# A change to a kernel

A Trainium2 kernel in raw Bass. Each change is traced through the code before it is run; then its result is given, and at the end why.

## The inputs

From the reference program:

~~~python
kernel_name = 'mk_flamingo_gated_d4_seqx_r8_6b99dd'
~~~

The reference program's inputs, by name, type and shape:

~~~text
x: float32 [8, 256, 128]
ctx_1024: float32 [8, 512, 128]
itok_BxS_8_8191: int32 [8, 256]
itok_BxS2_1_8191: int32 [8, 512]
mask_BxSxS2_if1: int32 [8, 256, 512]
mask_SxS2_bk0: bool [256, 512]
mask_BxS2_bk1: bool [8, 512]
g_xattn: float32 [4]
g_ffn: float32 [4]
L0_xattn_Wq: float32 [128, 128]
L0_xattn_bq: float32 [128]
L0_xattn_Wk: float32 [128, 128]
L0_xattn_bk: float32 [128]
L0_xattn_Wv: float32 [128, 128]
L0_xattn_bv: float32 [128]
L0_xattn_Wo: float32 [128, 128]
L0_xattn_bo: float32 [128]
L0_ffn_Wg: float32 [128, 8]
L0_ffn_W1: float32 [8, 128, 512]
L0_ffn_b1: float32 [8, 512]
L0_ffn_W2: float32 [8, 512, 128]
L0_ffn_b2: float32 [8, 128]
L1_xattn_w_query: float32 [128, 16, 64]
L1_xattn_b_query: float32 [16, 1, 64]
L1_xattn_w_value: float32 [128, 16, 64]
L1_xattn_b_value: float32 [16, 1, 64]
L1_xattn_w_key: float32 [128, 16, 64]
L1_xattn_b_key: float32 [16, 1, 64]
L1_xattn_w_projection: float32 [16, 128, 64]
L1_xattn_b_projection: float32 [1, 128]
L1_ffn_rhs: float32 [128, 128]
L2_xattn_W_q: float32 [128, 128]
L2_xattn_W_k: float32 [128, 128]
L2_xattn_W_v: float32 [128, 128]
L2_xattn_W_o: float32 [128, 128]
L2_ffn_router_W: float32 [128, 15]
L2_ffn_router_b: float32 [15]
L2_ffn_sW1: float32 [128, 128]
L2_ffn_sb1: float32 [128]
L2_ffn_sW2: float32 [128, 128]
L2_ffn_sb2: float32 [128]
L2_ffn_eW1: float32 [15, 128, 128]
L2_ffn_eb1: float32 [15, 128]
L2_ffn_eW2: float32 [15, 128, 128]
L2_ffn_eb2: float32 [15, 128]
L3_xattn_Wq: float32 [128, 128]
L3_xattn_bq: float32 [128]
L3_xattn_Wk: float32 [128, 128]
L3_xattn_bk: float32 [128]
L3_xattn_Wv: float32 [128, 128]
L3_xattn_bv: float32 [128]
L3_xattn_Wo: float32 [128, 128]
L3_xattn_bo: float32 [128]
L3_ffn_weight: float32 [128, 128]
L3_ffn_bias: float32 [128]
~~~

## The kernel

This version passes the check below. Parts that the changes do not touch are left out, as marked.

~~~python
from contextlib import ExitStack
import numpy as np
import concourse.bass as bass
from concourse import mybir
P = 128
B, S, S2, D = 8, 256, 512, 128
NTILE = B * S // P
QT = S // P
KT = S2 // P
CHUNK = 512
NCHUNK = B * S // CHUNK
HEADS = 16
# ... lines 13 to 31 left out
    def sb(self, name, shape, dt=F32):
        return self.stack.enter_context(self.nc.sbuf_tensor(f"{self.name}_{name}", shape, dt))
    def ps(self, name, shape, dt=F32):
        return self.stack.enter_context(self.nc.psum_tensor(f"{self.name}_{name}", shape, dt))
    def sem(self, name):
        handle = self.nc.alloc_semaphore(f"{self.name}_{name}")
        Phase.used.append(handle)
        return handle
# ... lines 40 to 50 left out
def load_phase(nc, io, res):
    with Phase(nc, "load") as ph:
        loaded, gates_in, gates_done = ph.sem("loaded"), ph.sem("gates_in"), ph.sem("gates_done")
        ones_done, cast_done = ph.sem("ones_done"), ph.sem("cast_done")
        raw_gates = ph.sb("raw_gates", [P, 8])
        res.qkv_in, res.ctx_in = ph.sem("qkv_in"), [ph.sem(f"ctx_in{i}") for i in range(CTX_LOADS)]
# ... lines 57 to 105 left out
    for _ in range(n):
# ... lines 107 to 115 left out
def norm_phase(nc, io, res, name, transposed=True, router=None):
# ... lines 117 to 197 left out
def layer0_attention(nc, io, res):
    scale = 1.0 / float(np.sqrt(L0_E))
# ... lines 200 to 204 left out
def attend_layer0(nc, io, res, outer, O, scale):
# ... lines 206 to 210 left out
    rows = L0_GROUPS * L0_HEADS
# ... lines 212 to 214 left out
    with Phase(nc, "a0a") as ph:
        first = ph.sb("first", [P, NTILE, 6 * rows])
# ... lines 217 to 248 left out
        res.stores = [(s, 96) for s in k_stored] + [(s, 16) for s in wk_stored + wv_stored]
# ... lines 250 to 263 left out
        with ph.block() as block:
            @block.gpsimd
            def _(pool):
# ... lines 267 to 269 left out
                def subtract(t, b):
# ... lines 271 to 273 left out
                def weighted(t, b):
# ... lines 275 to 318 left out
            def _(pe):
# ... lines 320 to 343 left out
                def bias(out, at, n):
# ... lines 345 to 514 left out
def project_out(nc, io, res, ph, O, wo_name, bo_name, gate, constants):
    wo = ph.sb("wo", [P, D])
# ... lines 517 to 592 left out
    def __init__(self, ph, io, res, E, top_k, w_name, b_name, constants=None):
        self.constants = constants
        self.io, self.res, self.E, self.top_k, self.w_name, self.b_name = io, res, E, top_k, w_name, b_name
# ... lines 596 to 605 left out
        self.w_in, self.logits, self.biased, self.topped, self.shifted, self.exped, self.summed, self.inverted, self.normed = (
            ph.sem(n) for n in ("router_in", "logits", "biased", "topped", "shifted", "exped", "summed", "inverted", "normed"))
# ... lines 608 to 657 left out
class LateValues:
    def __init__(self, ph, res, chunks, banks=None):
        self.res, self.chunks = res, chunks
# ... lines 661 to 681 left out
    def finish(self, sp):
# ... lines 683 to 708 left out
    first, pair, inv = ph.sb("first", [P, E]), ph.sb("pair", [P, NTILE]), ph.sb("inv", [P, NTILE])
# ... lines 710 to 829 left out
def queued_experts(nc, io, res, xn_dram, y_dram, weight, token, target):
# ... lines 831 to 834 left out
    with Phase(nc, "f0e") as ph:
# ... lines 836 to 853 left out
        weighted, added, zeroed, stats_done, aggr_done = ph.sem("weighted"), ph.sem("added"), ph.sem("zeroed"), ph.sem("stats_done"), ph.sem("aggr_done")
        with ph.block() as block:
            @block.sync
            def _(sp):
# ... lines 858 to 871 left out
                for c in range(NCHUNK):
                    rows = y_dram[2 * c * CHUNK:2 * (c + 1) * CHUNK]
# ... lines 874 to 964 left out
class SharedRouter(Router):
# ... lines 966 to 968 left out
        self.mask = ph.sb("mask", [P, NTILE, 15])
# ... lines 970 to 973 left out
    def vector(self, dve):
        super().vector(dve)
        mask, onehot, step = self.mask, self.onehot, self.step
# ... lines 977 to 1000 left out
def layer2_experts(nc, io, res):
    E = L2_EXPERTS
    LEAD, H_RING, B2_TURN = 3, 3, 6
    with Phase(nc, "f2") as outer:
# ... lines 1005 to 1007 left out
        with Phase(nc, "f2e") as ph:
# ... lines 1009 to 1018 left out
            with ph.block() as block:
                @block.tensor
                def _(pe):
                    def hide(e, c):
# ... lines 1023 to 1027 left out
                        pe.matmul(psH[n % H_RING][:], w1[:, e, :], res.xnT[:, c * CHUNK:(c + 1) * CHUNK], start=True, stop=True).then_inc(hidden, 1)
# ... lines 1029 to 1064 left out
                def _(act):
                    def hide(e):
                        if e == 0:
                            act.wait_ge(weights_in[0], 64)
                        for c in range(NCHUNK):
# ... lines 1070 to 1073 left out
                            act.activation(hT[e % (LEAD + 1)][:, c * CHUNK:(c + 1) * CHUNK], psH[n % H_RING][:], ACT.Relu, bias=b1[:, e:e + 1]).then_inc(acted, 1)
# ... lines 1075 to 1106 left out
HEAD_E = D // HEADS
PAIRS = HEADS // 2
COMBOS = ((0, 0), (0, 1), (0, 2), (1, 0), (1, 1), (2, 0))
HEAD_ROWS = len(COMBOS) * HEAD_E
GROUP_ROWS = 64
RUNS = ((0, 3), (3, 5), (5, 6))
N_COPIES = 6
RING = 3
V_COLS = 32
SLOT = HEAD_E + 1
QUAD = 4
QUADS = HEADS // QUAD
HALF = HEADS // 2
class LayerTwo:
    name, weights, keys, q_bias = "a2", "L2", 0, False
    scale = 1.0 / float(np.sqrt(HEAD_E))
    gate, sink, slopes = 2, 1.0, True
class LayerThree:
    name, weights, keys, q_bias = "a3", "L3", 1, True
    scale = float(D) ** -0.5
    gate, sink, slopes = 3, 0.0, False
def max_place(h, t):
    return (h // HALF * HALF + h % 2 * (HALF // 2) + h % HALF // 2) * QT + t
class NarrowBuffers:
    def __init__(self, nc, ph):
        self.k_op = [ph.sb(f"k_op{i}", [P, PAIRS, S2], BF16) for i in range(RING)]
        self.q_op = [ph.sb(f"q_op{i}", [P, PAIRS, S], BF16) for i in range(RING)]
        self.values = [ph.sb(f"values{i}", [P, KT, HEADS, V_COLS]) for i in range(RING)]
        self.wq, self.wv, self.wo = ([ph.sb(f"{n}{i}", [P, D]) for i in range(2)] for n in ("wq", "wv", "wo"))
        self.bq, self.bv, self.bo = ph.sb("bq", [P, 1]), ph.sb("bv", [P, 1]), ph.sb("bo", [1, D])
        self.pos_scr = nc.dram_tensor("pos_parts", [B, 3, S2], BF16).ap()
    def load_keys(self, sp, ks, u, r, sem):
        one = bass.ds(u, 1)
        for j in range(2):
            for first, end in RUNS:
                rows_j = slice(j * GROUP_ROWS + first * HEAD_E, j * GROUP_ROWS + end * HEAD_E)
                sp.dma_start(self.k_op[r][rows_j].rearrange("p t k -> p (t k)"),
                             ks[one, j, 0:end - first].rearrange("o c e t k -> (o c e) (t k)")).then_inc(sem, 16)
    def load_positions(self, sp, u, r, sem):
        for j, a in ((j, a) for j in range(2) for a in range(3)):
            at = j * GROUP_ROWS + HEAD_ROWS + 3 * a
            sp.dma_start(self.k_op[r][at:at + 3], self.pos_scr[bass.ds(u, 1)].rearrange("o c k -> (o c) k").unsqueeze(1).to_broadcast([3, PAIRS, S2])).then_inc(sem, 16)
# ... lines 1149 to 1151 left out
class NarrowConstants:
# ... lines 1153 to 1161 left out
    def sync(self, sp, io):
# ... lines 1163 to 1174 left out
        for r in range(RING):
            for j in range(2):
                at = j * GROUP_ROWS + HEAD_ROWS
                sp.dma_start(nb.q_op[r][at:at + 9], self.slopes_b[:, j * PAIRS:(j + 1) * PAIRS, :]).then_inc(self.placed, 16)
# ... lines 1179 to 1187 left out
    def vector(self, dve):
        p0, p1, p2 = (self.pos_parts[:, k, :] for k in range(3))
        cut = self.pos_cut
# ... lines 1191 to 1193 left out
        dve.tensor_copy(p0, self.posf[:]).then_inc(cut, 1)
        dve.wait_ge(cut, 2)
        dve.tensor_tensor(self.posr[:], self.posf[:], p0, ALU.subtract).then_inc(cut, 1)
# ... lines 1197 to 1199 left out
        dve.tensor_tensor(p2, self.posr[:], p1, ALU.subtract).then_inc(cut, 1)
# ... lines 1201 to 1239 left out
        pool.tensor_copy(nb.pad[:], self.pad_i[:]).then_inc(self.mask_done, 1)
        pool.wait_ge(self.mask_done, RING + 4)
def narrow_attention(nc, io, res, cfg):
    rows = HEAD_ROWS + (9 if cfg.slopes else 0)
    with Phase(nc, cfg.name) as ph:
# ... lines 1245 to 1252 stand in the diff
        madd = [ph.sb(f"madd{i}", [P, QT, S2], BF16) for i in range(RING)]
        maddT = [ph.sb(f"maddT{i}", [P, KT, S], BF16) for i in range(RING)]
        mx = [ph.sb(f"mx{i}", [P, HEADS * QT]) for i in range(RING)]
        max_rest = ph.sb("max_rest", [HALF * QT, P])
        max_parts = [ph.sb(f"max_parts{i}", [HALF * QT, 3, P], BF16) for i in range(2)]
        probs = ph.sb("probs", [P, 2 * QUAD, KT, S])
        OT = ph.sb("OT", [P, 2, S])
        den, rec = ph.sb("den", [P, 4, 4, 2]), ph.sb("rec", [P, 4, 4, 2])
        A = ph.sb("A", [P, QT, D])
        AT = ph.sb("AT", [P, S])
        junk = [ph.sb(f"junk{i}", [P, S2], BF16) for i in range(2)]
        carrier = [ph.sb(f"carrier{i}", [P, 1]) for i in range(2)]
        if cfg.slopes:
            mask_i = [ph.sb(f"mask{i}", [P, QT, S2], I32) for i in range(RING)]
# ... lines 1267 to 1270 left out
        psM = [ph.ps(f"psM{i}", [P, S2]) for i in range(2)]
        psE = [ph.ps(f"psE{i}", [P, 2, 2, S]) for i in range(2)]
        psO = ph.ps("psO", [P, 2, S])
        psX = ph.ps("psX", [P, CHUNK])
        stats_done, aggr_done = ph.sem("stats_done"), ph.sem("aggr_done")
        n_keys = 2 * len(RUNS) + 6 * cfg.slopes
        n_loads = n_keys + 2 * N_COPIES + 1
        biased, split = ph.sem("biased"), ph.sem("split")
        query_made, bias_scaled, bias_made, row_done = (ph.sem(n) for n in ("query_made", "bias_scaled", "bias_made", "row_done"))
        mask_in = [ph.sem(f"mask_in{i}") for i in range(RING)]
        loaded = [ph.sem(f"loaded{i}") for i in range(RING)]
# ... lines 1282 to 1296 stand in the diff
            if eng is nc.tensor:
                for v in range(2, B):
                    step(v, v % RING, v // RING, inner=True)
            else:
                with eng.Fori(0, (B - 2) // RING) as i:
# ... lines 1302 to 1307 stand in the diff
                def load_masks(u, r):
                    if cfg.slopes:
                        one = bass.ds(u, 1)
                        sp.dma_start(mask_i[r][:], io["mask"][one].rearrange("o (t p) k -> p (o t) k", p=P)).then_inc(mask_in[r], 16)
                        sp.dma_start(maskT_i[r][:], io["maskT"][one].rearrange("o (t p) q -> p (o t) q", p=P)).then_inc(mask_in[r], 16)
                def load_keys(u, r):
                    if u > 0:
                        nb.load_keys(sp, ks, u, r, loaded[r])
                        if cfg.slopes:
# ... lines 1317 to 1340 stand in the diff
                maxima(0, 0, 0)
                maxima(0, 0, 1)
                for v in range(2, B):
                    r = v % RING
                    sp.wait_ge(exped, (v - 2) * HEADS + 1)
                    load_masks(v, r)
                    load_keys(v, r)
                    load_queries(v, r)
# ... lines 1349 to 1353 left out
            def _(pool):
                def masks(u, r, turn, first):
                    if cfg.slopes:
                        pool.wait_ge(mask_in[r], 32 * (turn + 1))
                    if not first:
                        pool.wait_ge(exped, (u - RING + 1) * HEADS)
                    if cfg.slopes:
                        pool.tensor_scalar(madd[r][:], mask_i[r][:], 0.0, -BIG, ALU.is_equal, ALU.mult).then_inc(masked, 1)
                        pool.tensor_scalar(maddT[r][:], maskT_i[r][:], 0.0, -BIG, ALU.is_equal, ALU.mult).then_inc(masked, 1)
                    else:
                        pool.tensor_copy(padT_now[r][:], padT[:, bass.ds(u, 1), :].rearrange("p o k -> p (o k)")).then_inc(pad_taken, 1)
                        pool.tensor_tensor(madd[r][:], tri[:], pad[:, bass.ds(u, 1), :].to_broadcast([P, QT, S2]), ALU.mult).then_inc(pad_mixed, 1)
                        pool.wait_ge(pad_mixed, u + 1)
                        pool.tensor_scalar(madd[r][:], madd[r][:], BIG, None, ALU.subtract).then_inc(masked, 1)
                        pool.wait_ge(pad_taken, u + 1)
# ... lines 1369 to 1381 stand in the diff
                    if n >= 2:
                        pe.wait_ge(biased, n - 1)
                    pe.matmul(psM[n % 2][:], wq[:], res.xnT[:, n * CHUNK:(n + 1) * CHUNK], start=True, stop=True).then_inc(query_made, 1)
# ... lines 1385 to 1390 stand in the diff
                        for g in range(2):
                            n = t * 2 + g
                            last = pe.transpose(psX[:, n * P:(n + 1) * P], OT[:, g, t * P:(t + 1) * P], res.ident[:])
                    last.then_inc(out_turned, 1)
                def turn_back(u):
                    pe.wait_ge(normed, 2 * u + 2)
                    for t in range(QT):
                        last = pe.transpose(psX[:, t * P:(t + 1) * P], A[:, t, :], res.ident[:])
                    last.then_inc(back_turned, 1)
                def project(u):
# ... lines 1401 to 1411 stand in the diff
                    if not (first and n < 2):
                        pe.wait_ge(max_read, v * HEADS * QT + n - 1)
                    group = slice(j * GROUP_ROWS, j * GROUP_ROWS + rows)
# ... lines 1415 to 1425 stand in the diff
                        at = (s % 2 * 2 + k) * P
                        for j in range(2):
                            group = slice(j * GROUP_ROWS, j * GROUP_ROWS + rows + 3)
                            pe.matmul(psE[s % 2][:, j, k, :], k_op[r][group, s // 2, at:at + P], q_op[r][group, s // 2, :],
                                      start=(k == 0), stop=False, skip_group_check=True)
                def mask(r, s, j, row_group, last):
                    group = slice(row_group * GROUP_ROWS, (row_group + 1) * GROUP_ROWS)
                    return pe.matmul(psE[s % 2][:, j, :, :], res.identb[group, :], maddT[r][group, s % 2 * 2:s % 2 * 2 + 2, :],
                                     start=False, stop=last, skip_group_check=True)
                def weigh(w, r, quad, t, first):
                    if t == 0:
                        pe.wait_ge(exped, w * HEADS + (quad + 1) * QUAD)
                        if quad == 0 and not first:
                            pe.wait_ge(out_read, w)
                    g, s = quad // 2, quad % 2
                    for j in range(QUAD):
                        h = quad * QUAD + j
                        last = pe.matmul(psO[32 * j:32 * j + 32, g, :], values[r][:, t, h, :], probs[:, h % (2 * QUAD), t, :],
                                         start=(s == 0 and t == 0), stop=(s == 1 and t == KT - 1),
                                         tile_position=(0, 32 * j), skip_group_check=True)
# ... lines 1446 to 1479 stand in the diff
                                turn_out(v - 2)
                            if s == BACK_SLOT:
                                turn_back(v - 2)
                            if s == PROJECT_SLOT:
                                project(v - 2)
                        if take_max:
                            if s == MAX_SLOTS[0]:
                                if finish:
                                    pe.wait_ge(added, v - 1)
                                elif v >= 1:
                                    pe.wait_ge(max_split, 2 * n_split * v)
                                turn_maxima(v, r, 0)
                            if s == V_SLOT:
                                pe.wait_ge(max_split, 2 * n_split * v + n_split)
                                for t in range(KT):
                                    last = pe.matmul(psX[:, t * P:(t + 1) * P], cT[r][:, t * P:(t + 1) * P], wv[:], start=True, stop=True)
                                last.then_inc(v_made, 1)
                steps(pe, step)
                for t in range(KT):
                    weigh(B - 1, (B - 1) % RING, QUADS - 1, t, False)
                pe.wait_ge(added, B - 1)
                turn_out(B - 1)
                turn_back(B - 1)
                project(B - 1)
            @block.scalar
            def _(act):
                if cfg.q_bias:
# ... lines 1507 to 1515 stand in the diff
                def copy_back(u):
                    act.wait_ge(back_turned, u + 1)
                    act.copy(AT[:], psX[:, 0:S]).then_inc(back_copied, 1)
                def copy_values(v, r):
                    act.wait_ge(v_made, v + 1)
                    for s in range(2):
# ... lines 1522 to 1536 stand in the diff
                            if s == BACK_SLOT:
                                copy_back(v - 2)
                        if take_max and s == V_SLOT:
                            copy_values(v, r)
                steps(act, step)
                read_out(B - 1)
                copy_back(B - 1)
            @block.vector
            def _(dve):
                if cfg.q_bias:
                    dve.tensor_scalar(bqs[:], nb.bq[:], cfg.scale, None, ALU.mult).then_inc(bias_scaled, 1)
# ... lines 1548 to 1556 stand in the diff
                    dve.tensor_tensor(p2, y_rest[:], p1, ALU.subtract).then_inc(split, 1)
                if cfg.q_bias:
                    dve.wait_ge(bias_made, 1)
                    dve.tensor_tensor(bias_row[:], psX[0:1, 0:D], nb.bo[:], ALU.add).then_inc(row_done, 1)
                def normalise(u):
                    dve.wait_ge(out_turned, u + 1)
                    turned = psX[:].rearrange("p (n j m) -> p n j m", n=4, j=4)
                    dve.tensor_scalar(den[:], turned[:, :, :, HEAD_E:2 * SLOT:SLOT], cfg.sink, None, ALU.add).then_inc(den_done, 1)
                    dve.wait_ge(den_done, u + 1)
                    dve.reciprocal(rec[:], den[:]).then_inc(rec_done, 1)
                    dve.wait_ge(rec_done, u + 1)
                    for s in range(2):
                        dve.tensor_tensor(A[:].rearrange("p t (g s j c) -> p (t g) s j c", g=2, s=2, j=4)[:, :, s],
                                          turned[:, :, :, s * SLOT:s * SLOT + HEAD_E],
# ... lines 1571 to 1576 stand in the diff
                    t = s % 2
                    for j in range(2):
                        h = s // 2 * 2 + j
                        dve.wait_ge(max_scored, v * HEADS * QT + QT * s + j + 1)
                        dve.memset(carrier[j][:], 0.0)
                        dve.tensor_tensor_reduce(junk[j][:], psM[j][:], madd[r][:, t, :], 1.0, -3.0e38, ALU.add, ALU.max,
                                                 mx[r][:, max_place(h, t):max_place(h, t) + 1]).then_inc(max_read, 1)
                def split_max(v, half):
                    done = (2 * v + half) * n_split
                    dve.wait_ge(max_turned, 2 * v + half + 1)
                    m, parts = psX[0:HALF * QT, 0:P], max_parts[half]
                    dve.tensor_scalar(parts[:, 0, :], m, -1.0, None, ALU.mult).then_inc(max_split, 1)
                    dve.wait_ge(max_split, done + 1)
                    dve.scalar_tensor_tensor(max_rest[:], m, -1.0, parts[:, 0, :], ALU.mult, ALU.subtract).then_inc(max_split, 1)
                    dve.wait_ge(max_split, done + 2)
                    dve.tensor_copy(parts[:, 1, :], max_rest[:]).then_inc(max_split, 1)
                    dve.wait_ge(max_split, done + 3)
                    dve.tensor_tensor(parts[:, 2, :], max_rest[:], parts[:, 1, :], ALU.subtract).then_inc(max_split, 1)
                def step(v, r, turn, inner=False):
# ... lines 1596 to 1602 stand in the diff
                            tile_stats(dve, res, u * QT, QT, u * QT, stats_done, aggr_done)
                        if take_max:
# ... lines 1605 to 1611 stand in the diff
                                normalise(v - 2)
                            if s == PROJECT_SLOT:
# ... lines 1614 to 1620 stand in the diff
                add(B - 1)
                dve.wait_ge(added, B)
                tile_stats(dve, res, (B - 1) * QT, QT, (B - 1) * QT, stats_done, aggr_done)
                dve.wait_ge(aggr_done, NTILE)
WIDE_E = 64
WIDE_V = HEADS * WIDE_E
W_PAIRS = HEADS // 2
VC = WIDE_V // CHUNK
def layer1_attention(nc, io, res):
    scale = 1.0 / float(np.sqrt(WIDE_E))
# ... lines 1631 to 1633 left out
    with Phase(nc, "a1") as ph:
        wq, q_bias, wo, bias_row = res.wq1, res.q_bias, res.wo1, res.bias_row1
# ... lines 1636 to 1644 left out
        probs = [ph.sb(f"probs{i}", [P, 2, KT, S]) for i in range(2)]
# ... lines 1646 to 1649 left out
        psM = [ph.ps(f"psM{i}", [P, S2]) for i in range(2)]
        psE = [ph.ps(f"psE{i}", [P, 2, 2, S]) for i in range(halves)]
        psO = ph.ps("psO", [P, 2, S])
        psX = ph.ps("psX", [P, CHUNK])
# ... lines 1654 to 1659 left out
        max_in = [ph.sem(f"max_in{i}") for i in range(2)]
        scored, exped, weighted, o_read = ph.sem("scored"), ph.sem("exped"), ph.sem("weighted"), ph.sem("o_read")
# ... lines 1662 to 1665 left out
        TURN_SLOTS, PROJECT_SLOT = (5, 1), 2
# ... lines 1667 to 1677 left out
        def load(eng, dst, src, b, sem):
            rows = src[bass.ds(b, 1)].rearrange("o p a k -> (o p) (a k)")
            eng.dma_start(dst[:].rearrange("p a k -> p (a k)"), rows).then_inc(sem, 16)
# ... lines 1681 to 1683 left out
        def place(p, j, t):
            half, p = p // (W_PAIRS // 2), p % (W_PAIRS // 2)
            return half * HALF * QT + (j * W_PAIRS // 2 + p) * QT + t
        with ph.block() as block:
            @block.sync
            def _(sp):
                def maxima(b, r, half):
                    sp.wait_ge(max_cast, 2 * b + half + 1)
                    n, pairs = HALF, slice(half * W_PAIRS // 2, (half + 1) * W_PAIRS // 2)
                    for j in range(2):
                        row = max_row[r][j * WIDE_E:j * WIDE_E + 1, pairs, :].rearrange("o a (t q) -> o (a t) q", q=P)
                        sp.dma_start(row, max_b[half][j * n:(j + 1) * n, :]).then_inc(max_in[half], 16)
# ... lines 1696 to 1723 left out
            def _(pool):
# ... lines 1725 to 1729 left out
                def pairs(w, r, first):
                    for p in range(W_PAIRS):
# ... lines 1732 to 1738 left out
                        pool.wait_ge(exped, (n + 1) * halves)
                        pool.tensor_tensor(half_sum[:], probs[p % 2][:, :, 0:2, :], probs[p % 2][:, :, 2:4, :], ALU.add).then_inc(halved, 1)
                        if not (first and p < 2):
                            pool.wait_ge(weighted, 2 * (n - 1))
# ... lines 1743 to 1752 left out
            def _(pe):
                def query(v, p):
                    pe.matmul(psQ, wq[:, p * P:(p + 1) * P], res.xnT[:, bass.ds(v * S, S)], start=True, stop=True).then_inc(q_made, 1)
                def maximum(v, r, p, t, first):
                    g = 2 * p + t
                    pe.wait_ge(q_cast, v * W_PAIRS + p + 1)
                    pe.wait_ge(part_cast, v * W_PAIRS + p + 1)
                    if not first:
                        pe.wait_ge(max_read, 2 * (v * groups + g))
                    elif g >= M_SETS:
                        pe.wait_ge(max_read, 2 * (g - M_SETS + 1))
                    for j in range(2):
                        group = slice(j * WIDE_E, (j + 1) * WIDE_E)
                        pe.matmul(max_bank(g, j, first), qb[r][group, p, t * P:(t + 1) * P], kb[p % K_RING][group, :], start=True, stop=True).then_inc(max_scored, 1)
                def turn_maxima(v, r, half):
                    pe.wait_ge(max_read, 2 * (v * groups + (half + 1) * W_PAIRS))
                    pe.transpose(psT, mx[r][:, half * HALF * QT:(half + 1) * HALF * QT], res.ident[:]).then_inc(max_turned, 1)
                def score(w, r, p, half, first):
                    if p % (W_PAIRS // 2) == 0 and half == 0:
                        pe.wait_ge(max_in[p // (W_PAIRS // 2)], 32 * (w + 1))
                    if not (first and p == 0):
                        pe.wait_ge(exped, (w * W_PAIRS + p - 1) * halves + half + 1)
                    elif half == 0:
                        pe.wait_ge(max_read, 2 * (groups - 1))
                    for k in range(2):
                        at = (2 * half + k) * P
                        for j in range(2):
                            group = slice(j * WIDE_E, (j + 1) * WIDE_E)
                            pe.matmul(psE[half][:, j, k, :], kT[r][group, p, at:at + P], qT[r][group, p, :],
                                      start=(k == 0), stop=False, skip_group_check=True)
                    for j in range(2):
                        group = slice(j * WIDE_E, (j + 1) * WIDE_E)
                        pe.matmul(psE[half][:, j], res.onesb[group, :], max_row[r][group, p, :].unsqueeze(1).to_broadcast([WIDE_E, 2, S]),
                                  start=False, stop=True, skip_group_check=True).then_inc(scored, 1)
                def weigh(w, r, p, first):
                    n = w * W_PAIRS + p
                    pe.wait_ge(exped, (n + 1) * halves)
                    if not (first and p == 0):
                        pe.wait_ge(o_read, n)
                    for k in range(KT):
                        for j in range(2):
                            at = p * P + j * WIDE_E
                            pe.matmul(psO[j * WIDE_E:(j + 1) * WIDE_E, 0, :], values[r][:, k, at:at + WIDE_E], probs[p % 2][:, j, k, :],
                                      start=(k == 0), stop=False, tile_position=(0, j * WIDE_E), skip_group_check=True)
                    pe.wait_ge(summed, n + 1)
                    for j in range(2):
                        pe.matmul(psO[j * WIDE_E:(j + 1) * WIDE_E, 1, :], res.ones[:, 0:WIDE_E], key_sum[p % 2][:, j, :],
                                  start=False, stop=True, tile_position=(0, j * WIDE_E), skip_group_check=True).then_inc(weighted, 1)
# ... lines 1801 to 1808 left out
                def step(v, r, turn, inner=False):
                    take_max, take_exp, finish = inner or v < B, inner or v >= 1, inner or v >= 2
                    first, before = not inner and v <= 1, 1 - r
# ... lines 1812 to 1815 left out
                    for p in range(W_PAIRS):
                        if p == 0 and take_exp:
                            maximum(v - 1, before, W_PAIRS - 1, 1, not inner and v == 1)
                            pe.wait_ge(k_in[before], 16 * (turn + 1 - before))
# ... lines 1820 to 1858 left out
            def _(act):
# ... lines 1860 to 1874 left out
                def step(v, r, turn, inner=False):
                    take_max, take_exp, finish = inner or v < B, inner or v >= 1, inner or v >= 2
                    first, before = not inner and v <= 1, 1 - r
# ... lines 1878 to 1901 left out
            def _(dve):
# ... lines 1903 to 1915 left out
                def maximum(v, r, p, t, first=False):
                    n = v * groups + 2 * p + t
                    dve.wait_ge(max_scored, 2 * n + 2)
                    for j in range(2):
                        at = place(p, j, t)
                        dve.tensor_reduce(mx[r][:, at:at + 1], max_bank(2 * p + t, j, first), AX.X, ALU.max).then_inc(max_read, 1)
                def step(v, r, turn, inner=False):
                    take_max, take_exp, finish = inner or v < B, inner or v >= 1, inner or v >= 2
                    first, before = not inner and v <= 1, 1 - r
# ... lines 1925 to 2057 left out
def layer3_ternary(nc, io, res):
    with Phase(nc, "q3") as ph:
# ... lines 2060 to 2065 left out
        bias = ph.sb("bias", [P, D])
# ... lines 2067 to 2145 left out
def more_layouts(a, io):
    split = lambda w: w.reshape(w.shape[0], D // L0_E, L0_E).transpose(0, 2, 1)
# ... lines 2148 to 2176 left out
    for part in range(3):
# ... lines 2178 to 2186 left out
def build(nc, io):
    res = Resident()
    with Phase(nc, "res") as ph:
        res.X = ph.sb("X", [P, NTILE, D])
        res.xn = ph.sb("xn", [P, NTILE, D])
        res.xnT = ph.sb("xnT", [P, NTILE * P])
        res.stats, res.mv = ph.sb("stats", [P, NTILE, 6]), ph.sb("mv", [P, NTILE, 2])
        res.gates = ph.sb("gates", [P, 8])
        res.ident = ph.sb("ident", [P, P])
        res.identb = ph.sb("identb", [P, P], BF16)
        res.ones = ph.sb("ones", [P, P])
        res.onesb = ph.sb("onesb", [P, P], BF16)
        with Phase(nc, "ahead") as pa:
            res.wq1 = pa.sb("wq1", [P, WIDE_V])
            res.q_bias = pa.sb("q_bias", [P, W_PAIRS])
            res.wo1 = pa.sb("wo1", [P, W_PAIRS, D])
            res.bias_row1 = pa.sb("bias_row1", [1, D])
            res.keys = [nc.dram_tensor(f"keys{i}", [B, 2, 3, HEAD_E, PAIRS, S2], BF16).ap() for i in (2, 3)]
# ... lines 2205 to 2207 left out
            res.y_dram = nc.dram_tensor("f0_y", [2 * NTILE * P + L0_EXPERTS * L0_CAPACITY, D], F32).ap()
# ... lines 2209 to 2269 left out
~~~

## The check

Each version is built for the chip and then run in the instruction-level simulator with its race detector on. The run must end, and the outputs must be finite and agree with the reference within bounds. A version can fail by a data race, a semaphore race, a deadlock, NaN or inf, wrong values, a read of memory that it has not written, or a refusal by the build. The simulator fills memory that was never written with NaN and refuses most reads of bytes that still belong to an earlier tile.

## Change 1, to the kernel above

~~~diff
--- before.py
+++ after.py
@@ -1245,8 +1245,9 @@
         ks = res.keys[cfg.keys]
         nb = res.narrow
         k_op, q_op, values, wq, wv, wo = nb.k_op, nb.q_op, nb.values, nb.wq[cfg.keys], nb.wv[cfg.keys], nb.wo[cfg.keys]
-        bias_row, bqs = ph.sb("bias_row", [1, D]), ph.sb("bqs", [P, 1])
-        y = [ph.sb(f"y{i}", [P, CHUNK]) for i in range(2)]
+        bias_row, bqs, bias_tile = ph.sb("bias_row", [1, D]), ph.sb("bqs", [P, 1]), ph.sb("bias_tile", [P, D])
+        bias_spread, bias_tiled, bias_added = ph.sem("bias_spread"), ph.sem("bias_tiled"), ph.sem("bias_added")
+        y = [ph.sb(f"y{i}", [P, CHUNK]) for i in range(NCHUNK)]
         y_rest = ph.sb("y_rest", [P, CHUNK])
         y_parts = [ph.sb(f"y_parts{i}", [P, 3, CHUNK], BF16) for i in range(NCHUNK)]
         cT = [ph.sb(f"cT{i}", [P, S2]) for i in range(RING)]
@@ -1282,15 +1283,24 @@
         masked, half_masked = ph.sem("masked"), ph.sem("half_masked")
         max_scored, max_read = ph.sem("max_scored"), ph.sem("max_read")
         max_turned, max_split = ph.sem("max_turned"), ph.sem("max_split")
-        max_in = [ph.sem(f"max_in{i}") for i in range(2)]
+        max_in, max_in_other = ([ph.sem(f"{n}{i}") for i in range(2)] for n in ("max_in", "max_in_other"))
         v_made, v_out = ph.sem("v_made"), ph.sem("v_out")
         scored, exped, weighted = ph.sem("scored"), ph.sem("exped"), ph.sem("weighted")
         out_read, out_turned, den_done, rec_done, normed = (ph.sem(n) for n in ("out_read", "out_turned", "den_done", "rec_done", "normed"))
         back_turned, back_copied, projected, added = (ph.sem(n) for n in ("back_turned", "back_copied", "projected", "added"))
         pad_taken, pad_mixed = ph.sem("pad_taken"), ph.sem("pad_mixed")
-        MAX_SLOTS, READ_SLOT, OUT_SLOT, BACK_SLOT, PROJECT_SLOT, V_SLOT = (10, 1), 3, 5, 7, 9, 12
-        STATS_SLOT = PROJECT_SLOT - 1
+        LAG = 13
+        MAX_SLOTS, READ_SLOT, OUT_SLOT, BACK_SLOT, PROJECT_SLOT, V_SLOT = (8, 0), 1, 3, 5, 7, 11
+        def scored_now(v, r, s):
+            return (v - 1, (r - 1) % RING, s + HEADS - LAG) if s < LAG else (v, r, s - LAG)
+        STATS_SLOT = LAG - B + 1
         n_split = 4
+        def query_rows(eng, u, r, j):
+            n, b = u // 2, u % 2
+            for part, (first, end) in enumerate(RUNS):
+                for c in range(first, end):
+                    at = j * GROUP_ROWS + c * HEAD_E
+                    eng.dma_start(q_op[r][at:at + HEAD_E], y_parts[n][j * GROUP_ROWS:(j + 1) * GROUP_ROWS, part, b * S:(b + 1) * S]).then_inc(loaded[r], 16)
         def steps(eng, step):
             step(0, 0, 0)
             step(1, 1, 0)
@@ -1302,6 +1312,12 @@
                     for k in range(RING):
                         step(RING * i + 2 + k, (2 + k) % RING, i + (2 + k) // RING, inner=True)
             step(B, B % RING, 0)
+        def maxima_rows(eng, r, half, j, landed):
+            n = HALF // 2
+            for c in range(3):
+                at = j * GROUP_ROWS + rows + c
+                eng.dma_start(q_op[r][at:at + 1, half * n:(half + 1) * n, :].rearrange("o h (t q) -> o (h t) q", q=P),
+                              max_parts[half][j * n * QT:(j + 1) * n * QT, c, :]).then_inc(landed[half], 16)
         with ph.block() as block:
             @block.sync
             def _(sp):
@@ -1317,24 +1333,16 @@
                             nb.load_positions(sp, u, r, loaded[r])
                     sp.dma_start(cT[r][:], io["ctxT"][:, bass.ds(u * S2, S2)]).then_inc(loaded[r], 16)
                 def load_queries(u, r):
-                    n, b = u // 2, u % 2
-                    sp.wait_ge(split, 4 * n + 4)
-                    for part, (first, end) in enumerate(RUNS):
-                        for c in range(first, end):
-                            for j in range(2):
-                                at = j * GROUP_ROWS + c * HEAD_E
-                                sp.dma_start(q_op[r][at:at + HEAD_E], y_parts[n][j * GROUP_ROWS:(j + 1) * GROUP_ROWS, part, b * S:(b + 1) * S]).then_inc(loaded[r], 16)
+                    sp.wait_ge(split, 4 * (u // 2) + 4)
+                    for j in range(2):
+                        query_rows(sp, u, r, j)
                 def maxima(v, r, half):
                     sp.wait_ge(max_split, (2 * v + half + 1) * n_split)
-                    n = HALF // 2
-                    for c in range(3):
-                        for j in range(2):
-                            at = j * GROUP_ROWS + rows + c
-                            sp.dma_start(q_op[r][at:at + 1, half * n:(half + 1) * n, :].rearrange("o h (t q) -> o (h t) q", q=P),
-                                         max_parts[half][j * n * QT:(j + 1) * n * QT, c, :]).then_inc(max_in[half], 16)
+                    maxima_rows(sp, r, half, 0, max_in)
                 load_masks(0, 0)
                 load_keys(0, 0)
-                load_queries(0, 0)
+                sp.wait_ge(split, 4)
+                query_rows(sp, 0, 0, 0)
                 load_masks(1, 1)
                 load_keys(1, 1)
                 load_queries(1, 1)
@@ -1369,13 +1377,19 @@
                         for t in range(KT):
                             last = pool.tensor_scalar(maddT[r][:, t, :], triT[:, t, :], padT_now[r][:, t:t + 1], BIG, ALU.mult, ALU.subtract)
                         last.then_inc(masked, 1)
-                for u in range(RING):
+                for u in range(2):
                     masks(u, u, 0, True)
-                with pool.Fori(1, 2) as i:
-                    for r in range(RING):
-                        masks(RING * i + r, r, i, False)
-                for u in range(2 * RING, B):
-                    masks(u, u % RING, u // RING, False)
+                if cfg.q_bias:
+                    pool.wait_ge(bias_tiled, 1)
+                    for t in range(NTILE):
+                        pool.tensor_tensor(res.X[:, t, :], res.X[:, t, :], bias_tile[:], ALU.add).then_inc(bias_added, 1)
+                for v in range(B):
+                    pool.wait_ge(max_split, (2 * v + 1) * n_split)
+                    maxima_rows(pool, v % RING, 0, 1, max_in_other)
+                    if v + 2 < B:
+                        masks(v + 2, (v + 2) % RING, (v + 2) // RING, v + 2 < RING)
+                    pool.wait_ge(max_split, (2 * v + 2) * n_split)
+                    maxima_rows(pool, v % RING, 1, 1, max_in_other)
             @block.tensor
             def _(pe):
                 for n in range(NCHUNK):
@@ -1385,6 +1399,9 @@
                 if cfg.q_bias:
                     pe.matmul(psX[0:1, 0:D], nb.bv[:], wo[:], start=True, stop=True).then_inc(bias_made, 1)
                 pe.wait_ge(biased, NCHUNK)
+                if cfg.q_bias:
+                    pe.wait_ge(row_done, 1)
+                    pe.matmul(psX[:, 0:D], res.ones[0:1, :], bias_row[:], start=True, stop=True).then_inc(bias_spread, 1)
                 def turn_out(u):
                     pe.wait_ge(out_read, u + 1)
                     for t in range(QT):
@@ -1401,11 +1418,7 @@
                     pe.wait_ge(back_copied, u + 1)
                     for t in range(QT):
                         y = psX[:, t * P:(t + 1) * P]
-                        if cfg.q_bias:
-                            if t == 0:
-                                pe.wait_ge(row_done, 1)
-                            pe.matmul(y, res.ones[0:1, :], bias_row[:], start=True, stop=False)
-                        last = pe.matmul(y, AT[:, t * P:(t + 1) * P], wo[:], start=not cfg.q_bias, stop=True)
+                        last = pe.matmul(y, AT[:, t * P:(t + 1) * P], wo[:], start=True, stop=True)
                     last.then_inc(projected, 1)
                 def maximum(v, r, s, j, first):
                     n = QT * s + j
@@ -1415,11 +1428,14 @@
                     pe.matmul(psM[j][:], q_op[r][group, s // 2, s % 2 * P:(s % 2 + 1) * P], k_op[r][group, s // 2, :],
                               start=True, stop=True).then_inc(max_scored, 1)
                 def turn_maxima(v, r, half):
+                    if cfg.q_bias and r == 0 and half == 0:
+                        pe.wait_ge(bias_tiled, 1)
                     pe.wait_ge(max_read, (v * HEADS + (half + 1) * HALF) * QT)
                     pe.transpose(psX[0:HALF * QT, 0:P], mx[r][:, half * HALF * QT:(half + 1) * HALF * QT], res.ident[:]).then_inc(max_turned, 1)
                 def score(w, r, s, first):
                     if s % HALF == 0:
-                        pe.wait_ge(max_in[s // HALF], 96 * (w + 1))
+                        pe.wait_ge(max_in[s // HALF], 48 * (w + 1))
+                        pe.wait_ge(max_in_other[s // HALF], 48 * (w + 1))
                     if not (first and s < 2):
                         pe.wait_ge(exped, w * HEADS + s - 1)
                     for k in range(2):
@@ -1446,34 +1462,37 @@
                     if t == KT - 1:
                         last.then_inc(weighted, 1)
                 def step(v, r, turn, inner=False):
-                    take_max, take_exp, finish = inner or v < B, inner or v >= 1, inner or v >= 2
-                    before, first = (r - 1) % RING, not inner and v <= 1
+                    take_max, after_first, finish = inner or v < B, inner or v >= 1, inner or v >= 2
                     if take_max:
-                        if first and v == 0:
+                        if not inner and v == 0:
                             pe.wait_ge(nb.first_keys, 16 * n_keys)
                         pe.wait_ge(loaded[r], 16 * (n_loads * (turn + 1) - (n_keys if r == 0 else 0)))
-                    if take_exp:
-                        pe.wait_ge(masked, v * 2)
+                    if after_first:
                         pe.wait_ge(v_out, 2 * v)
-                    for s in range(HEADS):
+                    for s in range(HEADS if take_max else LAG):
+                        w, at, es = scored_now(v, r, s)
+                        take_exp = after_first or s >= LAG
+                        first = not inner and v == (0 if s >= LAG else 1)
                         if take_exp:
-                            score(v - 1, before, s, first)
-                            mask(before, s, 0, 0, False)
-                            mask(before, s, 1, 1, False).then_inc(half_masked, 1)
+                            if es == 0:
+                                pe.wait_ge(masked, 2 * (w + 1))
+                            score(w, at, es, first)
+                            mask(at, es, 0, 0, False)
+                            mask(at, es, 1, 1, False).then_inc(half_masked, 1)
                         if take_max:
                             for j in range(2):
-                                maximum(v, r, s, j, first and v == 0)
+                                maximum(v, r, s, j, not inner and v == 0)
                         if take_exp:
-                            pe.wait_ge(half_masked, (v - 1) * HEADS + s + 1)
-                            mask(before, s, 1, 0, True)
-                            mask(before, s, 0, 1, True).then_inc(scored, 1)
-                        quad, t = s // QUAD - 1, s % QUAD
+                            pe.wait_ge(half_masked, w * HEADS + es + 1)
+                            mask(at, es, 1, 0, True)
+                            mask(at, es, 0, 1, True).then_inc(scored, 1)
+                        quad, t = es // QUAD - 1, es % QUAD
                         if quad >= 0 and take_exp:
-                            weigh(v - 1, before, quad, t, first)
-                        if quad < 0 and finish:
-                            weigh(v - 2, (r - 2) % RING, QUADS - 1, t, False)
-                        if take_exp and s == MAX_SLOTS[1]:
-                            turn_maxima(v - 1, before, 1)
+                            weigh(w, at, quad, t, first)
+                        if quad < 0 and (inner or w >= 1):
+                            weigh(w - 1, (at - 1) % RING, QUADS - 1, t, False)
+                        if after_first and s == MAX_SLOTS[1]:
+                            turn_maxima(v - 1, (r - 1) % RING, 1)
                         if finish:
                             if s == OUT_SLOT:
                                 pe.wait_ge(max_split, 2 * n_split * v)
@@ -1507,9 +1526,12 @@
                     act.wait_ge(bias_scaled, 1)
                 for n in range(NCHUNK):
                     act.wait_ge(query_made, n + 1)
-                    if n >= 2:
-                        act.wait_ge(split, 4 * (n - 1))
-                    act.activation(y[n % 2][:], psM[n % 2][:], ACT.Identity, bias=bqs[:] if cfg.q_bias else 0.0, scale=cfg.scale).then_inc(biased, 1)
+                    act.activation(y[n][:], psM[n % 2][:], ACT.Identity, bias=bqs[:] if cfg.q_bias else 0.0, scale=cfg.scale).then_inc(biased, 1)
+                act.wait_ge(split, 4)
+                query_rows(act, 0, 0, 1)
+                if cfg.q_bias:
+                    act.wait_ge(bias_spread, 1)
+                    act.activation(bias_tile[:], psX[:, 0:D], ACT.Copy, scale=res.gates[:, cfg.gate:cfg.gate + 1]).then_inc(bias_tiled, 1)
                 def read_out(u):
                     act.wait_ge(weighted, (u + 1) * QUADS)
                     act.copy(OT[:], psO[:]).then_inc(out_read, 1)
@@ -1522,15 +1544,15 @@
                         act.copy(values[r][:].rearrange("p k (g s j) m -> p (k g) s j m", g=2, s=2)[:, :, s, :, s * SLOT:s * SLOT + HEAD_E],
                                  psX[:].rearrange("p (n s j c) -> p n s j c", s=2, j=4, c=HEAD_E)[:, :, s]).then_inc(v_out, 1)
                 def step(v, r, turn, inner=False):
-                    take_max, take_exp, finish = inner or v < B, inner or v >= 1, inner or v >= 2
-                    for s in range(HEADS):
-                        if take_exp:
-                            n = (v - 1) * HEADS + s
-                            act.wait_ge(scored, n + 1)
-                            if not (not inner and v == 1 and s < 2 * QUAD):
-                                act.wait_ge(weighted, (v - 1) * QUADS + s // QUAD - 1)
-                            head, k = s // 2 * 2 % (2 * QUAD), s % 2 * 2
-                            act.activation(probs[:, head:head + 2, k:k + 2, :], psE[s % 2][:], ACT.Exp).then_inc(exped, 1)
+                    take_max, after_first, finish = inner or v < B, inner or v >= 1, inner or v >= 2
+                    for s in range(HEADS if take_max else LAG):
+                        w, _, es = scored_now(v, r, s)
+                        if after_first or s >= LAG:
+                            act.wait_ge(scored, w * HEADS + es + 1)
+                            if inner or w > 0 or es >= 2 * QUAD:
+                                act.wait_ge(weighted, w * QUADS + es // QUAD - 1)
+                            head, k = es // 2 * 2 % (2 * QUAD), es % 2 * 2
+                            act.activation(probs[:, head:head + 2, k:k + 2, :], psE[es % 2][:], ACT.Exp).then_inc(exped, 1)
                         if finish:
                             if s == READ_SLOT:
                                 read_out(v - 2)
@@ -1548,9 +1570,9 @@
                 for n in range(NCHUNK):
                     dve.wait_ge(biased, n + 1)
                     p0, p1, p2 = (y_parts[n][:, k, :] for k in range(3))
-                    dve.tensor_copy(p0, y[n % 2][:]).then_inc(split, 1)
+                    dve.tensor_copy(p0, y[n][:]).then_inc(split, 1)
                     dve.wait_ge(split, 4 * n + 1)
-                    dve.tensor_tensor(y_rest[:], y[n % 2][:], p0, ALU.subtract).then_inc(split, 1)
+                    dve.tensor_tensor(y_rest[:], y[n][:], p0, ALU.subtract).then_inc(split, 1)
                     dve.wait_ge(split, 4 * n + 2)
                     dve.tensor_copy(p1, y_rest[:]).then_inc(split, 1)
                     dve.wait_ge(split, 4 * n + 3)
@@ -1571,6 +1593,8 @@
                                           rec[:, :, :, s:s + 1].to_broadcast([P, 4, 4, HEAD_E]), ALU.mult).then_inc(normed, 1)
                 def add(u):
                     dve.wait_ge(projected, u + 1)
+                    if cfg.q_bias:
+                        dve.wait_ge(bias_added, NTILE)
                     x = res.X[:, bass.ds(u * QT, QT), :].rearrange("p t d -> p (t d)")
                     dve.scalar_tensor_tensor(x, psX[:, 0:S], res.gates[:, cfg.gate:cfg.gate + 1], x, ALU.mult, ALU.add).then_inc(added, 1)
                 def maximum(v, r, s):
@@ -1596,7 +1620,7 @@
                     take_max, take_exp, finish = inner or v < B, inner or v >= 1, inner or v >= 2
                     if take_max:
                         dve.wait_ge(masked, 2 * v + 1)
-                    for s in range(HEADS):
+                    for s in range(HEADS if take_max else LAG):
                         if not inner and v == B and STATS_SLOT <= s < STATS_SLOT + B - 1:
                             u = s - STATS_SLOT
                             dve.wait_ge(added, u + 1)
@@ -1605,7 +1629,8 @@
                             maximum(v, r, s)
                         if take_exp and s == MAX_SLOTS[1]:
                             if inner or v >= 2:
-                                dve.wait_ge(max_in[1], 96 * (v - 1))
+                                dve.wait_ge(max_in[1], 48 * (v - 1))
+                                dve.wait_ge(max_in_other[1], 48 * (v - 1))
                             split_max(v - 1, 1)
                         if finish:
                             if s == OUT_SLOT:
@@ -1614,7 +1639,8 @@
                                 add(v - 2)
                         if take_max and s == MAX_SLOTS[0]:
                             if inner or v >= 1:
-                                dve.wait_ge(max_in[0], 96 * v)
+                                dve.wait_ge(max_in[0], 48 * v)
+                                dve.wait_ge(max_in_other[0], 48 * v)
                             split_max(v, 0)
                 steps(dve, step)
                 normalise(B - 1)
~~~

### Trace

1. Hunks in order:
 - `y` grows from 2 to NCHUNK buffers, and `bias_tile` plus three semaphores are added.
 - `max_in_other` is added. The slots become (8,0),1,3,5,7,11, with LAG 13, `scored_now`, and STATS_SLOT = 13-8+1 = 6.
 - `query_rows` and `maxima_rows` are factored out. Sync keeps row group j=0 of the maxima, and Pool takes j=1.
 - For unit 0 the queries split between sync (j=0) and act (j=1).
 - Pool's Fori becomes a static loop that interleaves maxima copies with `masks(v+2)`. For q_bias, Pool adds `bias_tile` into `res.X`.
 - PE makes `bias_spread` in psX, `project` loses its bias matmul, and scores run 13 slots after their maxima.
 - Act and DVE follow: shifted exp, waits on two semaphores, and a wait on `bias_added`.

2. Prologue. y has 2048/512 = 4 buffers, so removing act's `split` wait leaves no reuse. PE still holds psM with `biased >= n-1`. Act's `query_rows(act,0,0,1)` follows `split >= 4`, when y_parts[0] is complete. loaded[0] receives 6 from sync, 6 from act and 1 for cT, which is 13 increments of 16. `n_loads - n_keys` = 2*6+1 = 13, so it agrees.

3. Bias path in psX. `bias_made` is read by DVE, which raises `row_done`. PE waits `row_done` before overwriting psX[:,0:D], and `bias_row` is written by that same DVE instruction. Act waits `bias_spread`, reads psX, and raises `bias_tiled`. The next psX writer is `turn_maxima(0,0,0)` at step 0 slot 8, which waits `bias_tiled` because r==0 and half==0. None of DVE's four chunks needs PE beyond the queries, so there is no cycle.

4. Is the bias arithmetic the same? Before, it was X + gate*(bias + A·wo). Now X gets gate*bias through `scale=res.gates[:, cfg.gate:...]`, then gate*(A·wo). These are equal. Pool adds SBUF fp32 tiles, which is legal because it touches no PSUM. The Trainium skill says ACTIVATE takes scale as a per-partition pointer. It mentions special operand handling for Copy without saying that forbids this scale, so a small doubt stays. DVE's `add` waits `bias_added >= 16`, and Pool gives one increment per tile, 16 in all, so the read-modify-write of X is ordered.

5. Slot shift by hand.
 - Step 0, s=13..15: w=0, es=0..2.
 - Step 1, s=0..12: w=0, es=3..15; s=13: w=1, es=0.
 - Step 8 has 13 slots: w=7, es=3..15.

 All 16 scores of each unit are covered once. `first` is true exactly for w=0. `masked >= 2*(w+1)` is waited at es=0.

6. Weigh. The last quad of w-1 runs at es=0..3 of w, so it ends at step w+1, s=0. Quad 0 of w begins at es=4, which is step w+1, s=1, and waits `out_read >= w`. Does act reach `read_out(w-1)`? It is at READ_SLOT 1 of step w+1, after the exp of es=4. PE issues that score before the weigh, and that exp needs `weighted >= 4w`, met at s=0. The loop closes without deadlock. In step 0, s=0 has es=3 and w=-1, and `(inner or w >= 1)` excludes it.

7. Probs reuse. es writes heads es//2*2 mod 8, last held by the quad two before, and `w*4 + es//4 - 1` counts exactly through that quad. For w=0, es<8 it is skipped. For w=1, es=0 it asks 3, reached at es=15 of w=0, step 1 s=12, one slot earlier. Values of w are copied at slot 11 and gated by `v_out >= 2v` at the next step, and weigh reads them from s=1.

8. psX rotation, step v:
 - Slot 0: transposes half 1 of v-1, after `v_out >= 2v`.
 - Slot 3: waits `max_split` 8v.
 - Slot 5: waits `normed`.
 - Slot 7: waits `back_copied`.
 - Slot 8: waits `added >= v-1` (or 8v splits for v=1).
 - Slot 11: waits 8v+4 splits.

 Every previous reader is covered. DVE's slots are issued in matching order: normalise at 3, add at 7, split at 8.

9. Are maxima ready in time? Half 0 of v is split at step v slot 8 and consumed at s=13. Half 1 is split at step v+1 slot 0 and consumed at es=8, s=5. Each semaphore gets 3 copies, 48 per unit, and PE waits 48*(w+1) on both. DVE waits 48v on both before rewriting max_parts[0], and 48(v-1) for half 1. That means all landed, as the skill requires for DMA counts.

10. Can Pool's order lock?
 - v=0: wait max_split 4, copy, then `masks(2)` wants mask_in[2].
 - Sync loads unit 2 after `maxima(0,0,1)` (max_split 8, step 1 s=0) and exped >= 1 (step 0 s=13, fed by the copy Pool already issued).
 - Pool then copies half 1, needed only at step 1 s=5.
 - v=1: `masks(3)` waits exped 16, step 1 s=12, which needs Pool's earlier half-1 copy of unit 0, already issued. mask_in[0] = 64 comes from loads after exped 17.
 - Exped 17 is es=0 of unit 1, fed by Pool's half 0 copy issued just before the masks.
 - Last: v=5 makes masks(7), and v=6 and 7 copy only.

 Sync's later maxima calls (lines 1349-1353) are left out. With unit v-1's maxima following unit v's loads, no cycle arises.

11. Buffer reuse on early loads. exped >= (v-2)*16+1 implies every exp of unit v-3 is done, so k_op, q_op, cT and the masks of slot r are free. madd/maddT keep the exped (u-2)*16 wait.

12. STATS_SLOT 6..12 covers u=0..6 within 13 slots. u=6 at s=12 waits added 7, done at slot 7 of the same step. The tail handles u=7.

13. Space. PSUM is unchanged at 8 banks (2+4+1+1). SBUF grows by two 2 KiB buffers and 512 bytes. The total depends on left-out allocations (pad, tri), so it cannot be formed, and this remains a residual risk, as does the semaphore count.

14. Weighing: no printed wait is missing or cyclic. The riskiest new access is Pool's in-place update of res.X, closed by `dve.wait_ge(bias_added, NTILE)`, next to the reuse of psX closed by the `bias_tiled` wait in `turn_maxima`. Remaining doubts are the unseen space total and the Copy scale operand. The forecast is a pass.

Verdict before the run: it passes the check (chance of passing: 77 in 100).

### Result

The version passed the check. It also gave the right result on a Trainium2 chip.

## Why change 1 passed

A near version deadlocked:

~~~text
DeadlockException: Deadlock detected!
simulate(): machine quiescent with 62 timeline(s) still parked — deadlock:
  core 0 I-11139: parked on SemWait { wait: SyncWait { sync_type: semaphore, id: 164, ant_name: Some("a2_scored"), wait_mode: sem_ge_imm, wait_value: Some(1), wait_reg: None }, receive_overhead_ns: 8 }
  core 0 I-11675: parked on SemWait { wait: SyncWait { sync_type: semaphore, id: 156, ant_name: Some("a2_max_scored"), wait_mode: sem_ge_imm, wait_value: Some(27), wait_reg: None }, receive_overhead_ns: 7 }
[cut]
~~~

From that version to this one (the hunks that bear on the fault; 6 others are left out):

~~~diff
--- before.py
+++ after.py
@@ -1378,5 +1378,5 @@
                             last = pool.tensor_scalar(maddT[r][:, t, :], triT[:, t, :], padT_now[r][:, t:t + 1], BIG, ALU.mult, ALU.subtract)
                         last.then_inc(masked, 1)
-                for u in range(RING):
+                for u in range(2):
                     masks(u, u, 0, True)
                 if cfg.q_bias:
@@ -1386,9 +1386,9 @@
                 for v in range(B):
                     pool.wait_ge(max_split, (2 * v + 1) * n_split)
-                    maxima_rows(pool, v % RING, 0, 1)
-                    if RING <= v + 2 < B:
-                        masks(v + 2, (v + 2) % RING, (v + 2) // RING, False)
+                    maxima_rows(pool, v % RING, 0, 1, max_in_other)
+                    if v + 2 < B:
+                        masks(v + 2, (v + 2) % RING, (v + 2) // RING, v + 2 < RING)
                     pool.wait_ge(max_split, (2 * v + 2) * n_split)
-                    maxima_rows(pool, v % RING, 1, 1)
+                    maxima_rows(pool, v % RING, 1, 1, max_in_other)
             @block.tensor
             def _(pe):
~~~

The most fragile place is Pool's queue, which now holds both the mask work and half of the maxima copies. `score(0, 0, 0, ...)` needs the row group 1 copies from `maxima_rows(pool, ...)`. Sync loads unit 2's masks only after `sp.wait_ge(exped, (v - 2) * HEADS + 1)`, which is exped 1, so after that first score. If Pool does `masks(2)` first, its wait on `mask_in[2]` sits in front of the copies that exped 1 depends on.

Here `for u in range(2):` leaves units 0 and 1, whose masks sync loads before any wait on `exped`. `masks(v + 2, ...)` comes after the half 0 copies of unit v, so `masks(2)` no longer precedes them.

The near version had `for u in range(RING):`, which put `masks(2)` first. The message agrees. Act is parked on `a2_scored` 1, the first score. The `a2_max_scored` wait of 27 equals 2*13+0+1, slot 13 of step 0, where PE issues `score` before `maximum`. That PE, Pool and sync were also parked in the cycle is likely; the printed message does not show their waits. The rule comes from the code: each wait on a queue blocks what follows it there.

The trace in hindsight. Step 10 decided it: "wait max_split 4, copy, then `masks(2)` wants mask_in[2]" is the order that separates this version from the deadlocked one. It also runs the later trips correctly: exped 16 and `mask_in[0]` 64 for `masks(3)`, loads after exped 17. Step 14 ranked the `res.X` update as riskiest, though the near version broke at the Pool order of step 10. Step 10 rested its sync part on left-out lines. The pass settles step 13's doubts on space and semaphore count, and step 4's on the Copy scale operand, which the run on the chip supports too.

To carry over. When DMA issue is moved onto a queue that already waits for loads, check that no earlier wait on that queue needs a load which is itself gated by work that consumes the moved DMA, and trace it for the first units.
